# A change to a kernel

A Trainium2 kernel in raw Bass. Each change is traced through the code before it is run; then its result is given, and at the end why.

## The inputs

From the reference program:

~~~python
kernel_name = 'mk_vit_tower_d1_tok_img1024_r4_cdf952'
~~~

The reference program's inputs, by name, type and shape:

~~~text
x: float32 [16, 3, 256, 256]
L0_tok_scharr: float32 [2, 1, 3, 3]
L0_attn_W_dq: float32 [256, 64]
L0_attn_W_uq: float32 [64, 256]
L0_attn_W_dkv: float32 [256, 64]
L0_attn_W_uk: float32 [64, 256]
L0_attn_W_uv: float32 [64, 256]
L0_attn_W_o: float32 [256, 256]
L0_ffn_weight: float32 [256, 256]
~~~

## The kernel

This version passes the check below. Parts that the changes do not touch are left out, as marked.

~~~python
import concourse.bass as bass
from concourse import mybir
from contextlib import ExitStack
F32 = mybir.dt.float32
BF16 = mybir.dt.bfloat16
ALU = mybir.AluOpType
ACT = mybir.ActivationFunctionType
AX = mybir.AxisListType
P = 128
IMAGES = 16
CH = 3
S = 256
D = 256
T = S // P
DC = 64
H = 16
DK = D // H
GRAY = (0.2989, 0.587, 0.114)
EPS = 1e-5
TAPS = 3
FILTERS = 2
RB = 32
NB = S // RB
RI = RB + TAPS - 1
KC = TAPS * RI
W2 = D + 2
PARTS = 3
SLOTS = 2 * PARTS
SLOTS_OF_PART = (slice(0, 5, 4), slice(1, 6, 4), slice(2, 4))
PRODUCTS = 6
FROM_Q = ((0, 0), (1, 0), (0, 2))
FROM_K = ((4, 1), (4, 1), (3, 1))
KQ = PRODUCTS * DK
KM = KQ + PARTS
G = 4
NG = H // G
HALF = H // T
VW = 32
MASK = -3.0e38
SCALE = DK ** -0.5
def held(count):
    return max(count, 0) if isinstance(count, int) else count
class At:
    def __init__(self, j, u, off):
        self.n = 2 * j + (u + off)
        self.slot = (u + off) % 2
        self.turn = j + ((u + off) // 2 + 1)
        self.live = not isinstance(self.n, int) or 0 <= self.n < IMAGES
def steps(engine, step, ahead, behind, first=None, last=None):
    first = -ahead if first is None else first
    last = IMAGES - 1 + behind if last is None else last
    lo = (behind + 3) // 2 * 2
    hi = (IMAGES - ahead) // 2 * 2
    for k in range(first, lo):
        step(k // 2, k % 2)
    if last >= hi:
        with engine.Fori(lo // 2, hi // 2) as j:
            for u in range(2):
                step(j, u)
    for k in range(hi, last + 1):
        step(k // 2, k % 2)
def build(nc, x, scharr, w_dq, w_uq, w_dkv, w_uk, w_uv, w_o, w_ffn, out):
    gray_dram = nc.dram_tensor("gray_padded", [IMAGES, S + 2, W2], F32, kind="Internal").ap()
    parts_dram = nc.dram_tensor("qk_parts", [IMAGES, SLOTS, T, P, S], BF16, kind="Internal").ap()
    attn_dram = nc.dram_tensor("attn_scratch", [IMAGES, S, D], F32, kind="Internal").ap()
    with ExitStack() as ctx:
        def sb(name, shape, dt=F32):
            return ctx.enter_context(nc.sbuf_tensor(name, shape, dt))
        def sem(name):
            return ctx.enter_context(nc.semaphore(name))
# ... lines 71 to 74 left out
        cap_kq = sb("cap_kq", [P, P])
        band = sb("band", [P, FILTERS, RB])
        w_c = sb("w_c", [P, T, 2 * DC])
        w_q = sb("w_q", [P, T, DK, HALF])
        w_k = sb("w_k", [P, T, DK, HALF])
        w_v = sb("w_v", [P, D])
        w_out = sb("w_out", [P, T, D])
# ... lines 82 to 84 left out
        bank = ctx.enter_context(nc.psum_tensor("bank", [P, 8, 512], F32))
        shared = sb("shared", [P, 8192])
        x_sb = shared[:, 0:2 * CH * T * D].rearrange("p (s c t w) -> p s c t w", s=2, c=CH, t=T)
        rows = shared[:, 4096:8192].rearrange("p (s b w) -> p s b w", s=2, b=NB)
        gray = sb("gray", [P, 2, T, W2])
        edge = sb("edge", [P, T, FILTERS, D])
        stats = sb("stats", [P, T, 6])
        mv = sb("mv", [P, T, 2])
# ... lines 93 to 100 left out
        ps_xt = bank[:, 0, :].rearrange("p (c s) -> p c s", c=T)
        ps_edge = bank[:, 1:3, :].rearrange("p t (f w) -> p t f w", f=FILTERS)
        ps_c = bank[:, 3, 0:S]
        ps_qk = bank[:, 4:6, :].rearrange("p i (t s) -> p i t s", t=T)
# ... lines 105 to 108 left out
        neg_max = sb("neg_max", [P, T, H])
        max_rest = sb("max_rest", [P, T, HALF])
        max_parts = sb("max_parts", [P, T, PARTS, HALF], BF16)
        max_rows = sb("max_rows", [PARTS * HALF, S], BF16)
        probs = shared[:, 0:NG * G * (S + P)].rearrange("p (g h s) -> p g h s", g=NG, h=G)
        o_un = shared[:, NG * G * (S + P):].rearrange("p (s g q) -> p s g q", s=2, g=NG)
# ... lines 115 to 135 left out
        taps = neg_max[:, :, :].rearrange("p t h -> p (t h)")[:, 0:FILTERS * TAPS] \
            .rearrange("p (f y) -> p f y", f=FILTERS)
        diag = v_now[:, 0, 0, :, :].rearrange("p h d -> p (h d)")[:, 0:TAPS * RB] \
            .rearrange("p (y m) -> p y m", y=TAPS)
        zeros = v_now[:, 0, 1, :, :].rearrange("p h d -> p (h d)")[0:IMAGES, 0:W2]
        raw_q = v_now[:, 1, 0, :, :].rearrange("p h d -> p (h d)")[:, 0:D]
        raw_k = v_now[:, 1, 0, :, :].rearrange("p h d -> p (h d)")[:, D:2 * D]
# ... lines 143 to 145 left out
        ps_w = bank[:, 7, :].rearrange("p (c o) -> p c o", c=T)
        taps_in = sem("taps_in")
        ffn_in = sem("ffn_in")
        up_in = sem("up_in")
        weights_in = sem("weights_in")
        zeroed = sem("zeroed")
        edges_out = sem("edges_out")
        cleared = sem("cleared")
        drawn = sem("drawn")
        padded = sem("padded")
        band_step = sem("band_step")
# ... lines 157 to 165 left out
        gray_out = [sem(f"gray_out{i}") for i in range(2)]
        rows_in = [sem(f"rows_in{i}") for i in range(2)]
        parts_out = [sem(f"parts_out{i}") for i in range(2)]
        bordered = sem("bordered")
# ... lines 170 to 229 left out
        block = ctx.enter_context(nc.Block())
        @block.sync
        def _(sp):
            def load_x(a):
                sp.dma_start(x_sb[:, a.slot, :, :, :],
                             x[bass.ds(a.n, 1)].rearrange("a c (t p) w -> p (a c) t w", p=P)
                             ).then_inc(x_in[a.slot], 16)
            def front(j, u):
                later, ahead, done = At(j, u, 4), At(j, u, 2), At(j, u, -3)
                first = isinstance(ahead.n, int) and ahead.n == 0
                if done.live:
                    sp.wait_ge(part2_done, done.n + 1)
                    sp.sem_inc(passed[0])
                    sp.dma_start(parts_dram[bass.ds(done.n, 1)].rearrange("a c t p s -> p (a c t) s"),
                                 parts[:, done.slot, :, :, :].rearrange("p c t s -> p (c t) s")
                                 ).then_inc(parts_out[done.slot], 16)
                if ahead.live:
                    image = ahead.n * ((S + 2) * W2)
                    starts = [image + dx if isinstance(image, int) else sp.snap(image + dx)
                              for dx in range(TAPS)]
                    sp.wait_ge(gray_done, ahead.n + 1)
                    sp.sem_inc(passed[0])
                    sp.dma_start(gray_dram[bass.ds(ahead.n, 1), 1:S + 1, :]
                                 .rearrange("a (t p) w -> p (a t) w", p=P),
                                 gray[:, ahead.slot, :, :]).then_inc(gray_out[ahead.slot], 16)
                    if later.live and not first:
                        load_x(later)
                    sp.wait_ge(filters_done, held(T * (ahead.n - 1)))
                    sp.sem_inc(passed[0])
                    sp.wait_ge(gray_out[ahead.slot], 16 * ahead.turn)
                    sp.sem_inc(passed[0])
                    if isinstance(ahead.n, int) and ahead.n < 2:
                        sp.wait_ge(edges_out, 32)
                        sp.wait_ge(padded, 3)
                    for dx in range(TAPS):
                        sp.dma_start(rows[dx * RI:(dx + 1) * RI, ahead.slot, :, :],
                                     bass.AP(gray_dram.tensor, starts[dx],
                                             [[W2, RI], [RB * W2, NB], [1, D]])
                                     ).then_inc(rows_in[ahead.slot], 16)
                if first:
                    load_x(later)
            block_of_slot = T * P * S
            def load_operands(a, hf):
                image = a.n * (SLOTS * block_of_slot)
                for st, pairs in ((q_st, FROM_Q), (k_st, FROM_K)):
                    for i, (first, stride) in enumerate(pairs):
                        start = image + (first * block_of_slot + hf * P * S)
                        start = start if isinstance(start, int) else sp.snap(start)
                        sp.dma_start(st[i * 2 * DK:(i + 1) * 2 * DK, a.slot, hf * HALF:(hf + 1) * HALF, :],
                                     bass.AP(parts_dram.tensor, start,
                                             [[stride * block_of_slot, 2], [HALF * S, DK], [1, HALF * S]])
                                     ).then_inc(st_in[a.slot][hf], 16)
            def rows_of_max(a, hf):
                sp.wait_ge(mt_copied, 2 * a.n + hf + 1)
                sp.sem_inc(passed[0])
                sp.dma_start(q_st[KQ:KM, a.slot, hf * HALF:(hf + 1) * HALF, :],
                             max_rows[:, :]).then_inc(row_in[hf], 16)
            def attention(j, u):
                ahead, here, done, past = At(j, u, 1), At(j, u, 0), At(j, u, -1), At(j, u, -2)
                if done.live:
                    rows_of_max(done, 1)
                if ahead.live and not (isinstance(ahead.n, int) and ahead.n < 1):
                    sp.wait_ge(k1_done, held(NG * (ahead.n - 2) + 2))
                    sp.sem_inc(passed[0])
                    load_operands(ahead, 0)
                if here.live:
                    rows_of_max(here, 0)
                if ahead.live and not (isinstance(ahead.n, int) and ahead.n < 1):
                    sp.wait_ge(k1_done, held(NG * (ahead.n - 1)))
                    sp.sem_inc(passed[0])
                    load_operands(ahead, 1)
                if past.live:
                    sp.wait_ge(attn_done, T * (past.n + 1))
                    sp.dma_start(attn_dram[bass.ds(past.n, 1)].rearrange("a (t p) d -> p (a t) d", p=P),
                                 attn[:, :, :]).then_inc(attn_out, 16)
            def tail(j, u):
                ahead, done = At(j, u, 2), At(j, u, -1)
                if ahead.live:
                    sp.wait_ge(at_done, held(ahead.n - 1))
                    if isinstance(ahead.n, int):
                        sp.wait_ge(attn_out, 16 * IMAGES if ahead.n >= 2 else 16 * (ahead.n + 3))
                    sp.dma_start(a_sb[:, ahead.slot, :, :],
                                 attn_dram[bass.ds(ahead.n, 1)].rearrange("a (t p) d -> p (a t) d", p=P)
                                 ).then_inc(a_in[ahead.slot], 16)
                if done.live:
                    sp.wait_ge(z_done, done.n + 1)
                    sp.dma_start(out[bass.ds(done.n, 1)].rearrange("a (t p) d -> p (a t) d", p=P),
                                 z[:, done.slot, :, :]).then_inc(z_out[done.slot], 16)
            LAST_X = IMAGES - 3
            load_x(At(0, 0, 0))
            load_x(At(0, 1, 0))
            sp.wait_ge(padded, 1)
            for dx in range(TAPS):
                sp.dma_start(taps[dx * RI:(dx + 1) * RI, :, :].unsqueeze(3),
                             bass.AP(scharr.tensor, scharr.offset + dx,
                                     [[0, RI], [TAPS * TAPS, FILTERS], [TAPS, TAPS], [1, 1]]),
                             allow_slow_non_contiguous=True).then_inc(taps_in, 16)
            sp.wait_ge(zeroed, 1)
            for row in (0, S + 1):
                sp.dma_start(gray_dram[:, row, :], zeros).then_inc(edges_out, 16)
            front(-1, 0)
            sp.dma_start(raw_q[0:DC, :], w_uq).then_inc(up_in, 16)
            sp.dma_start(raw_k[DC:2 * DC, :], w_uk).then_inc(up_in, 16)
            sp.dma_start(w_c[:, :, 0:DC], w_dq.rearrange("(t p) c -> p t c", p=P)).then_inc(weights_in, 16)
            sp.dma_start(w_c[:, :, DC:2 * DC], w_dkv.rearrange("(t p) c -> p t c", p=P)).then_inc(weights_in, 16)
            sp.dma_start(w_v[DC:2 * DC, :], w_uv).then_inc(weights_in, 16)
            sp.dma_start(raw_w, w_ffn.rearrange("(t p) i -> p t i", p=P)).then_inc(ffn_in, 16)
            sp.dma_start(w_out[:, :, :], w_o.rearrange("(t p) n -> p t n", p=P)).then_inc(weights_in, 16)
            steps(sp, front, 4, 3, first=-1, last=LAST_X)
            sp.wait_ge(parts_out[0], 16)
            load_operands(At(0, 0, 0), 0)
            load_operands(At(0, 0, 0), 1)
            for k in range(LAST_X + 1, IMAGES + 3):
                front(k // 2, k % 2)
# ... lines 344 to 351 left out
            for s in range(2):
                sp.wait_ge(z_out[s], 16 * IMAGES // 2)
        @block.gpsimd
        def _(pool):
            pool.memset(neg_max[:, :, :], 0.0).then_inc(padded, 1)
            for s in range(2):
                pool.wait_ge(padded, s + 1)
                pool.memset(rows[96:P, s, :, :], 0.0).then_inc(padded, 1)
            pool.wait_ge(padded, 3)
            pool.memset(v_now[:, 0, :, :, :], 0.0).then_inc(zeroed, 1)
            pool.memset(gray[:, :, :, 0:1], 0.0)
            pool.memset(gray[:, :, :, W2 - 1:W2], 0.0).then_inc(bordered, 1)
            pool.memset(ident[:, :], 0.0).then_inc(cleared, 1)
            pool.memset(ident_bf[:, :], 0.0).then_inc(cleared, 1)
            pool.memset(mask_qk[:, :, :], 0.0).then_inc(cleared, 1)
            pool.memset(mask_kq[:, :, :], 0.0).then_inc(cleared, 1)
            pool.memset(cap_kq[:, :], -MASK).then_inc(cleared, 1)
            pool.wait_ge(zeroed, 1)
            for dx in range(TAPS):
                if dx:
                    pool.wait_ge(drawn, dx)
                pool.affine_select(out=diag, in_=diag, compare_op=ALU.not_equal, fill=1.0,
                                   base=-dx * RI, pattern=[[-1, TAPS], [-1, RB]],
                                   channel_multiplier=1).then_inc(drawn, 1)
            pool.wait_ge(cleared, 5)
            for m in (ident, ident_bf):
                pool.affine_select(out=m[:, :], in_=m[:, :], compare_op=ALU.not_equal, fill=1.0, base=0,
                                   pattern=[[-1, P]], channel_multiplier=1).then_inc(drawn, 1)
            pool.affine_select(out=mask_qk[:, :, :], in_=mask_qk[:, :, :], compare_op=ALU.is_ge, fill=MASK,
                               base=0, pattern=[[0, G], [-1, P]], channel_multiplier=1).then_inc(drawn, 1)
            pool.affine_select(out=mask_kq[:, :, :], in_=mask_kq[:, :, :], compare_op=ALU.is_ge, fill=MASK,
                               base=0, pattern=[[0, 2], [1, P]], channel_multiplier=-1).then_inc(drawn, 1)
            pool.affine_select(out=cap_kq[:, :], in_=cap_kq[:, :], compare_op=ALU.is_ge, fill=MASK,
                               base=0, pattern=[[1, P]], channel_multiplier=-1).then_inc(drawn, 1)
            pool.wait_ge(drawn, TAPS + 5)
            pool.memset(k_st[KQ:KM, :, :, :], 1.0).then_inc(ones_set, 1)
            pool.wait_ge(ones_set, 1)
            def front(j, u):
                done = At(j, u, -2)
                if done.live:
                    pool.wait_ge(part1_done, done.n + 1)
                    pool.tensor_tensor(parts[:, done.slot, SLOTS_OF_PART[2], :, :], rest[:, :, :, :],
                                       parts[:, done.slot, SLOTS_OF_PART[1], :, :],
                                       ALU.subtract).then_inc(part2_done, 1)
            def cut_max(a, hf):
                k = 2 * a.n + hf + 1
                heads = slice(hf * HALF, (hf + 1) * HALF)
                pool.wait_ge(max_hi_done, NG * a.n + 2 * hf + 2)
                pool.wait_ge(max_lo_done, NG * a.n + 2 * hf + 2)
                pool.wait_ge(mt_done, held(k - 1))
                pool.sem_inc(passed[1])
                pool.tensor_copy(max_parts[:, :, 0, :], neg_max[:, :, heads]).then_inc(cut[0], 1)
                pool.wait_ge(cut[0], k)
# ... lines 405 to 412 left out
            def attention(j, u):
# ... lines 414 to 416 left out
                if here.live:
# ... lines 418 to 420 left out
                    for t in range(T):
                        last = pool.tensor_copy(v_now[:, here.slot, t, :, 0:DK],
                                                v_all[:, bass.ds(here.n, 1), t, :]
                                                .rearrange("p a (h d) -> p (a h) d", d=DK))
                    last.then_inc(v_ready, 1)
            steps(pool, front, 0, 2)
            pool.wait_ge(band_ready, 1)
            pool.wait_ge(up_ready, 1)
            pool.wait_ge(edges_out, 32)
            pool.memset(v_now[:, :, :, :, DK:VW], 1.0).then_inc(ones_set, 1)
            pool.wait_ge(v_copied, IMAGES)
            pool.wait_ge(ones_set, 2)
            steps(pool, attention, 0, 1)
        @block.scalar
        def _(act):
            def front(j, u):
                ahead, here, done, past = At(j, u, 2), At(j, u, 0), At(j, u, -1), At(j, u, -2)
                if ahead.live:
                    act.wait_ge(x_in[ahead.slot], 16 * ahead.turn)
                    act.wait_ge(gray_out[ahead.slot], held(16 * (ahead.turn - 1)))
                    nc.scalar.activation(gray[:, ahead.slot, :, 1:D + 1], x_sb[:, ahead.slot, 0, :, :],
                                         ACT.Copy, scale=GRAY[0]).then_inc(red_done, 1)
                if here.live:
                    for t in range(T):
                        act.wait_ge(filters_done, T * here.n + t + 1)
                        act.wait_ge(h_done, held(T * (here.n - 1) + t + 1))
                        nc.scalar.activation(edge[:, t, :, :], ps_edge[:, t, :, :], ACT.Abs).then_inc(abs_done, 1)
                if done.live:
                    act.wait_ge(xt_done, done.n + 1)
                    nc.scalar.copy(xn_t[:, :, :], ps_xt).then_inc(xt_copied, 1)
                if here.live:
                    act.wait_ge(var_done, here.n + 1)
                    nc.scalar.activation(std[:, :], var[:, :], ACT.Sqrt).then_inc(std_done, 1)
                if past.live:
                    act.wait_ge(qk_done, past.n + 1)
                    act.wait_ge(parts_out[past.slot], held(16 * (past.turn - 1)))
                    nc.scalar.copy(parts[:, past.slot, SLOTS_OF_PART[0], :, :], ps_qk[:, :, :, :]
                                   ).then_inc(part0_done, 1)
                if done.live:
                    act.wait_ge(c_done, done.n + 1)
                    act.wait_ge(v_done, held(done.n - 1))
                    nc.scalar.copy(c_t[:, done.slot, :], ps_c).then_inc(c_copied, 1)
                if past.live:
                    act.wait_ge(v_done, past.n + 1)
                    nc.scalar.copy(v_all[:, bass.ds(past.n, 1), :, :].rearrange("p a t d -> p (a t) d"),
                                   ps_v).then_inc(v_copied, 1)
            def copy_max_rows(a, hf):
                act.wait_ge(mt_done, 2 * a.n + hf + 1)
                if hf:
                    act.wait_ge(row_in[0], 16 * (a.n + 1))
                else:
                    act.wait_ge(row_in[1], held(16 * a.n))
                nc.scalar.copy(max_rows[:, :], ps_mt[0:PARTS * HALF, 0:S]).then_inc(mt_copied, 1)
            def attention(j, u):
                here, done, past = At(j, u, 0), At(j, u, -1), At(j, u, -2)
                for g in range(NG):
# ... lines 477 to 486 left out
                    if done.live:
                        act.wait_ge(capped, at + 1)
                        nc.scalar.activation(probs[:, g, :, S:S + P], ps_k1, ACT.Exp,
                                             scale=SCALE).then_inc(exp1_done, 1)
                    late = done if g >= 2 else past
                    if late.live:
                        lg = (g - 2) % NG
# ... lines 494 to 505 left out
                    act.wait_ge(proj_done, held(ahead.n))
                    nc.scalar.copy(a_t[:, :, :], ps_at[ahead.slot]).then_inc(at_copied, 1)
                if here.live:
                    act.wait_ge(var2_done, here.n + 1)
                    nc.scalar.activation(std[:, :], var[:, :], ACT.Sqrt).then_inc(std2_done, 1)
            act.wait_ge(bordered, 1)
            steps(act, front, 2, 2)
            act.wait_ge(gray_done, IMAGES)
            act.wait_ge(filters_done, T * IMAGES)
            steps(act, attention, 0, 2)
            act.wait_ge(sign_ready, 1)
            steps(act, tail, 1, 1)
        @block.vector
        def _(dve):
            nc.vector.memset(raw_q[DC:2 * DC, :], 0.0)
            nc.vector.memset(raw_k[0:DC, :], 0.0)
            nc.vector.memset(w_v[0:DC, :], 0.0)
            def make_band():
                dve.wait_ge(taps_in, 3 * 16)
                dve.wait_ge(drawn, TAPS)
                done = 0
                for f in range(FILTERS):
                    nc.vector.tensor_scalar(band[:, f, :], diag[:, 0, :], taps[:, f, 0:1], None,
                                            ALU.mult).then_inc(band_step, 1)
                    done += 1
                    for dy in range(1, TAPS):
                        dve.wait_ge(band_step, done)
                        nc.vector.scalar_tensor_tensor(band[:, f, :], diag[:, dy, :], taps[:, f, dy:dy + 1],
                                                       band[:, f, :], ALU.mult, ALU.add).then_inc(band_step, 1)
                        done += 1
                dve.wait_ge(band_step, done)
                nc.vector.tensor_scalar(band[:, :, :], band[:, :, :], 0.5, None,
                                        ALU.mult).then_inc(band_ready, 1)
            def make_weights():
                dve.wait_ge(up_in, 2 * 16)
                for w, raw in ((w_q, raw_q), (w_k, raw_k)):
                    last = nc.vector.tensor_copy(w[:, :, :, :],
                                                 raw.rearrange("p (t h d) -> p t d h", t=T, d=DK))
                last.then_inc(up_ready, 1)
                dve.wait_ge(ffn_in, 16)
                nc.vector.tensor_scalar(above, raw_w, 0.0, None, ALU.is_gt).then_inc(compared, 1)
                dve.wait_ge(compared, 1)
                nc.vector.scalar_tensor_tensor(signs[:, :, :], raw_w, 0.0, above,
                                               ALU.is_lt, ALU.subtract).then_inc(compared, 1)
                dve.wait_ge(turned, 1)
                nc.vector.tensor_scalar(w_sign[:, :, :], ps_w, -1.0, None, ALU.mult).then_inc(sign_ready, 1)
            def front(j, u):
                ahead, here, past = At(j, u, 2), At(j, u, 0), At(j, u, -2)
                if ahead.live:
                    g = gray[:, ahead.slot, :, 1:D + 1]
                    dve.wait_ge(red_done, ahead.n + 1)
                    nc.vector.scalar_tensor_tensor(g, x_sb[:, ahead.slot, 1, :, :], GRAY[1], g,
                                                   ALU.mult, ALU.add).then_inc(green_done, 1)
                    dve.wait_ge(green_done, ahead.n + 1)
                    nc.vector.scalar_tensor_tensor(g, x_sb[:, ahead.slot, 2, :, :], GRAY[2], g,
                                                   ALU.mult, ALU.add).then_inc(gray_done, 1)
                if here.live:
                    for t in range(T):
                        dve.wait_ge(abs_done, T * here.n + t + 1)
                        nc.vector.tensor_tensor(
                            h_all[:, bass.ds(here.n, 1), t, :].rearrange("p a d -> p (a d)"),
                            edge[:, t, 0, :], edge[:, t, 1, :], ALU.add).then_inc(h_done, 1)
                    for t in range(T):
                        dve.wait_ge(h_done, T * here.n + t + 1)
                        dve.sem_inc(passed[2])
                        nc.vector.bn_stats(stats[:, t, :], h_all[:, bass.ds(here.n, 1), t, :]
                                           .rearrange("p a d -> p (a d)")).then_inc(stats_done, 1)
                    for t in range(T):
                        dve.wait_ge(stats_done, T * here.n + t + 1)
                        dve.sem_inc(passed[2])
                        nc.vector.bn_aggr(mv[:, t, :], stats[:, t, :]).then_inc(mv_done, 1)
                    dve.wait_ge(mv_done, T * (here.n + 1))
                    nc.vector.tensor_scalar(var[:, :], mv[:, :, 1], EPS, None, ALU.add).then_inc(var_done, 1)
                if here.live:
                    dve.wait_ge(std_done, here.n + 1)
                    nc.vector.reciprocal(rstd[:, :], std[:, :]).then_inc(rstd_done, 1)
                    dve.wait_ge(rstd_done, here.n + 1)
                    dve.wait_ge(xt_done, held(here.n))
                    for t in range(T):
                        nc.vector.tensor_scalar(xn[:, t, :], h_all[:, bass.ds(here.n, 1), t, :]
                                                .rearrange("p a d -> p (a d)"),
                                                mv[:, t, 0:1], rstd[:, t:t + 1],
                                                ALU.subtract, ALU.mult).then_inc(xn_done, 1)
                if past.live:
                    p0, p1 = (parts[:, past.slot, s, :, :] for s in SLOTS_OF_PART[:2])
                    dve.wait_ge(part0_done, past.n + 1)
                    dve.wait_ge(part2_done, held(past.n))
                    nc.vector.tensor_tensor(rest[:, :, :, :], ps_qk[:, :, :, :], p0,
                                            ALU.subtract).then_inc(rest_done, 1)
                    dve.wait_ge(rest_done, past.n + 1)
                    nc.vector.tensor_copy(p1, rest[:, :, :, :]).then_inc(part1_done, 1)
            def normalize(a, t):
                k = T * a.n + t + 1
                o = ps_m.rearrange("p (h d) -> p h d", d=VW)
                dve.wait_ge(ot_done, k)
                nc.vector.reciprocal(recip[:, t, :], o[:, :, DK]).then_inc(recip_done, 1)
                dve.wait_ge(recip_done, k)
                dve.wait_ge(attn_out, held(16 * a.n))
                nc.vector.tensor_tensor(attn[:, t, :].rearrange("p (h d) -> p h d", d=DK), o[:, :, 0:DK],
                                        recip[:, t, :].unsqueeze(2).to_broadcast([P, H, DK]),
                                        ALU.mult).then_inc(attn_done, 1)
            def attention(j, u):
                here, done, past = At(j, u, 0), At(j, u, -1), At(j, u, -2)
                for g in range(NG):
# ... lines 610 to 613 left out
                    if here.live:
# ... lines 615 to 617 left out
                        nc.vector.tensor_reduce(neg_max[:, 1, heads], ps_hi, AX.X, ALU.max,
                                                negate=True).then_inc(max_hi_done, 1)
                    if here.live:
                        dve.wait_ge(lo_done, at + 1)
                        nc.vector.tensor_reduce(neg_max[:, 0, heads], ps_lo, AX.X, ALU.max,
                                                negate=True).then_inc(max_lo_done, 1)
                    if done.live:
                        dve.wait_ge(k1_done, NG * done.n + g + 1)
                        nc.vector.tensor_tensor(ps_k1, ps_k1,
                                                cap_kq[:, :].unsqueeze(1).to_broadcast([P, G, P]),
                                                ALU.min).then_inc(capped, 1)
                    if g == 3 and past.live:
                        normalize(past, 1)
            def tail(j, u):
                here, done = At(j, u, 0), At(j, u, -1)
                if here.live:
                    dve.wait_ge(proj_done, here.n + 1)
                    dve.wait_ge(z_done, held(here.n - 1))
                    nc.vector.tensor_tensor(y[:, here.slot, :, :], ps_y[here.slot],
                                            h_all[:, bass.ds(here.n, 1), :, :]
                                            .rearrange("p a t d -> p (a t) d"), ALU.add).then_inc(y_done, 1)
                    dve.wait_ge(y_done, here.n + 1)
# ... lines 640 to 650 left out
                    dve.wait_ge(rstd2_done, here.n + 1)
                    dve.wait_ge(yt_done, held(here.n))
                    for t in range(T):
                        nc.vector.tensor_scalar(yn[:, t, :], y[:, here.slot, t, :],
                                                mv[:, t, 0:1], rstd[:, t:t + 1],
                                                ALU.subtract, ALU.mult).then_inc(yn_done, 1)
                if done.live:
                    dve.wait_ge(ffn_done, done.n + 1)
                    dve.wait_ge(z_out[done.slot], held(16 * (done.turn - 1)))
                    nc.vector.tensor_tensor(z[:, done.slot, :, :], ps_z[done.slot],
                                            y[:, done.slot, :, :], ALU.add).then_inc(z_done, 1)
            def front_step(j, u):
                front(j, u)
                if isinstance(j, int) and 2 * j + u == -2:
                    make_band()
                if isinstance(j, int) and 2 * j + u == -1:
                    make_weights()
            steps(dve, front_step, 2, 2)
            dve.wait_ge(drawn, TAPS + 5)
            steps(dve, attention, 0, 2)
            steps(dve, tail, 0, 1)
        @block.tensor
        def _(pe):
            def turn(dst, src, done):
                for c in range(T):
                    for t in range(T):
                        last = nc.tensor.transpose(dst[:, c, t * P:(t + 1) * P],
                                                   src[:, t, c * P:(c + 1) * P], ident[:, :])
                last.then_inc(done, 1)
            def filters(here, t):
                for f in range(FILTERS):
                    for b in range(P // RB):
                        last = nc.tensor.matmul(ps_edge[b * RB:(b + 1) * RB, t, f, :], band[:, f, :],
                                                rows[:, here.slot, t * (P // RB) + b, :],
                                                start=True, stop=True)
                last.then_inc(filters_done, 1)
            def front(j, u):
                here, done, past = At(j, u, 0), At(j, u, -1), At(j, u, -2)
                if here.live:
                    pe.wait_ge(rows_in[here.slot], 3 * 16 * here.turn)
                    for t in range(T):
                        pe.wait_ge(abs_done, held(T * (here.n - 1) + t + 1))
                        filters(here, t)
                if done.live:
                    pe.wait_ge(xn_done, T * (done.n + 1))
                    pe.wait_ge(xt_copied, held(done.n))
                    turn(ps_xt, xn, xt_done)
                if past.live:
                    pe.wait_ge(c_copied, past.n + 1)
                    pe.wait_ge(rest_done, held(past.n))
                    for i, w in enumerate((w_q, w_k)):
                        for t in range(T):
                            last = nc.tensor.matmul(ps_qk[:, i, t, :],
                                                    w[:, t, :, :].rearrange("p d h -> p (d h)"),
                                                    c_t[:, past.slot, :], start=True, stop=True)
                    last.then_inc(qk_done, 1)
                if done.live:
                    pe.wait_ge(xt_copied, done.n + 1)
                    for c in range(T):
                        last = nc.tensor.matmul(ps_c, w_c[:, c, :], xn_t[:, c, :],
                                                start=(c == 0), stop=(c == T - 1))
                    last.then_inc(c_done, 1)
                if past.live:
                    pe.wait_ge(v_copied, held(past.n))
                    for t in range(T):
                        last = nc.tensor.matmul(ps_v[:, t, :], c_t[:, past.slot, t * P:(t + 1) * P], w_v[:, :],
                                                start=True, stop=True)
                    last.then_inc(v_done, 1)
            two = G // 2
            def hi_scores(a, g):
# ... lines 721 to 723 left out
                if g % 2 == 0:
                    pe.wait_ge(st_in[a.slot][g // 2], PRODUCTS * 16 * a.turn)
                pe.wait_ge(max_hi_done, held(at))
                for b in range(2):
                    for i in range(two):
                        hh = g * G + b * two + i
                        nc.tensor.matmul(ps_hi[:, b * two + i, :], q[:, hh, P:S], k[:, hh, :],
                                         start=(i == 0), stop=False, skip_group_check=True)
                    last = nc.tensor.matmul(ps_hi[:, b * two:(b + 1) * two, P:S], ident_bf[:, :],
                                            mask_qk[:, 0:two, :], start=False, stop=True,
                                            skip_group_check=True)
                last.then_inc(hi_done, 1)
            def lo_scores(a, g):
                q = q_st[0:KQ, a.slot, :, :]
                k = k_st[0:KQ, a.slot, :, :]
                pe.wait_ge(max_lo_done, held(NG * a.n + g))
                for i in range(G):
                    hh = g * G + i
                    nc.tensor.matmul(ps_lo[:, i, :], q[:, hh, 0:P], k[:, hh, 0:P],
                                     start=(i == 0), stop=False, skip_group_check=True)
                nc.tensor.matmul(ps_lo[:, :, :], ident_bf[:, :], mask_qk[:, :, :], start=False, stop=True,
                                 skip_group_check=True).then_inc(lo_done, 1)
            def key_scores(a, g):
                at = NG * a.n + g
# ... lines 748 to 752 left out
                for b in range(2):
                    for i in range(two):
                        hh = g * G + b * two + i
                        nc.tensor.matmul(ps_k0[:, b * two + i, :], k[:, hh, 0:P], q[:, hh, :],
                                         start=(i == 0), stop=False, skip_group_check=True)
                    last = nc.tensor.matmul(ps_k0[:, b * two:(b + 1) * two, 0:P], ident_bf[:, :],
                                            mask_kq[:, :, :], start=False, stop=True,
                                            skip_group_check=True)
                last.then_inc(k0_done, 1)
                pe.wait_ge(exp1_done, held(at))
                for i in range(G):
                    hh = g * G + i
                    last = nc.tensor.matmul(ps_k1[:, i, :], k[:, hh, P:S], q[:, hh, P:S],
                                            start=True, stop=True)
                last.then_inc(k1_done, 1)
            def values(a, g):
# ... lines 769 to 773 left out
                for i in range(G):
                    nc.tensor.matmul(ps_o[i * VW:(i + 1) * VW, :], v_now[:, a.slot, 0, g * G + i, :],
                                     probs[:, g, i, 0:S], start=True, stop=False, skip_group_check=True)
                for i in range(G):
                    last = nc.tensor.matmul(ps_o[i * VW:(i + 1) * VW, P:S], v_now[:, a.slot, 1, g * G + i, :],
                                            probs[:, g, i, S:S + P], start=False, stop=True,
                                            skip_group_check=True)
                last.then_inc(o_done, 1)
            def turn_max(a, hf):
                pe.wait_ge(cut[3], 2 * a.n + hf + 1)
                pe.wait_ge(mt_copied, held(2 * a.n + hf))
                for t in range(T):
                    last = nc.tensor.transpose(ps_mt[0:PARTS * HALF, t * P:(t + 1) * P],
                                               max_parts[:, t, :, :].rearrange("p c h -> p (c h)"),
                                               ident_bf[:, :])
                last.then_inc(mt_done, 1)
            def turn_output(a, t):
                for g in range(NG):
                    last = nc.tensor.transpose(ps_m[:, g * P:(g + 1) * P],
                                               o_un[:, a.slot, g, t * P:(t + 1) * P], ident[:, :])
                last.then_inc(ot_done, 1)
            def attention(j, u):
                here, done, past = At(j, u, 0), At(j, u, -1), At(j, u, -2)
                for g in range(NG):
# ... lines 798 to 807 left out
                    if g == 3 and past.live:
                        pe.wait_ge(attn_done, T * past.n + 1)
                        turn_output(past, 1)
                    late = done if g >= 2 else past
                    if late.live:
                        values(late, (g - 2) % NG)
                    if g == 2 and past.live:
                        pe.wait_ge(mt_copied, 2 * (past.n + 2) + 1 if here.live else 2 * IMAGES)
                        pe.wait_ge(attn_done, held(T * past.n))
                        pe.wait_ge(o_copied, NG * (past.n + 1))
                        turn_output(past, 0)
            def product(dst, src_t, w, done):
                for t in range(T):
                    for c in range(T):
                        last = nc.tensor.matmul(dst[:, t, :], src_t[:, c, t * P:(t + 1) * P], w[:, c, :],
                                                start=(c == 0), stop=(c == T - 1))
                last.then_inc(done, 1)
            def tail(j, u):
                ahead, here, done = At(j, u, 1), At(j, u, 0), At(j, u, -1)
                if here.live:
                    pe.wait_ge(at_copied, here.n + 1)
                    pe.wait_ge(y_done, held(here.n - 1))
                    product(ps_y[here.slot], a_t, w_out, proj_done)
                if done.live:
                    pe.wait_ge(yn_done, T * (done.n + 1))
                    pe.wait_ge(yt_copied, held(done.n - 1))
                    turn(ps_yt[done.slot], yn, yt_done)
                if ahead.live:
                    pe.wait_ge(a_in[ahead.slot], 16 * ahead.turn)
                    pe.wait_ge(at_copied, held(ahead.n - 1))
                    turn(ps_at[ahead.slot], a_sb[:, ahead.slot, :, :], at_done)
                if done.live:
                    pe.wait_ge(yt_copied, done.n + 1)
                    pe.wait_ge(z_done, held(done.n - 1))
                    if isinstance(done.n, int) and done.n == 0:
                        pe.wait_ge(attn_done, T * IMAGES)
                    product(ps_z[done.slot], yn_t, w_sign, ffn_done)
            pe.wait_ge(drawn, TAPS + 5)
            pe.wait_ge(band_ready, 1)
            pe.wait_ge(compared, 2)
            turn(ps_w, signs, turned)
            pe.wait_ge(up_ready, 1)
            pe.wait_ge(weights_in, 4 * 16)
            steps(pe, front, 0, 2)
            pe.wait_ge(xt_copied, IMAGES)
            pe.wait_ge(abs_done, T * IMAGES)
            pe.wait_ge(c_copied, IMAGES)
            pe.wait_ge(ones_set, 1)
            pe.wait_ge(rest_done, IMAGES)
            pe.wait_ge(v_copied, IMAGES)
            pe.wait_ge(sign_ready, 1)
            steps(pe, attention, 0, 2)
            pe.wait_ge(max_lo_done, NG * IMAGES)
            pe.wait_ge(exp1_done, NG * IMAGES)
            pe.wait_ge(o_copied, NG * IMAGES)
            steps(pe, tail, 1, 1)
_INS = ['x', 'L0_tok_scharr', 'L0_attn_W_dq', 'L0_attn_W_uq', 'L0_attn_W_dkv', 'L0_attn_W_uk',
        'L0_attn_W_uv', 'L0_attn_W_o', 'L0_ffn_weight']
def kernel(**inputs):
# ... lines 867 to 872 left out
    for name in _INS:
        a = _np.ascontiguousarray(inputs[name])
        arrays[f"in_{name}"] = a
        args.append(nc.dram_tensor(f"in_{name}", a.shape, _mybir.dt.from_np(a.dtype), kind="ExternalInput").ap())
    out = nc.dram_tensor("out_dram", (IMAGES, S, D), F32, kind="ExternalOutput").ap()
# ... lines 878 to 881 left out
~~~

## The check

Each version is built for the chip and then run in the instruction-level simulator with its race detector on. The run must end, and the outputs must be finite and agree with the reference within bounds. A version can fail by a data race, a semaphore race, a deadlock, NaN or inf, wrong values, a read of memory that it has not written, or a refusal by the build. The simulator fills memory that was never written with NaN and refuses most reads of bytes that still belong to an earlier tile. The race detector takes semaphore waits and drains, with what follows from them, as order. Queue order serves between TensorE's matmuls and transposes, except in the row-tile case below; on another engine it does not order a compute instruction's write after an earlier compute instruction's read, whatever the distance. It also counts as data races, when nothing orders them, two engines on one PSUM bank and 32-partition quadrant, reads included; two matmuls from different row tiles of one tiling mode into one bank and quadrant; and two Pool instructions in which different Q7 cores both read or both write the same 16 partitions, the cores being counted from each operand's start partition. A wait on an engine's compute instruction covers its earlier compute instructions. Most reads of SBUF or PSUM bytes last written under another tensor's name are refused, padding included.

## Change 1, to the kernel above

~~~diff
--- before.py
+++ after.py
@@ -23,6 +23,8 @@
 NB = S // RB
 RI = RB + TAPS - 1
 KC = TAPS * RI
+FOOT = TAPS * RB
+ROW_LOADS = TAPS + RI - RB
 W2 = D + 2
 PARTS = 3
 SLOTS = 2 * PARTS
@@ -245,8 +247,10 @@
                                  ).then_inc(parts_out[done.slot], 16)
                 if ahead.live:
                     image = ahead.n * ((S + 2) * W2)
-                    starts = [image + dx if isinstance(image, int) else sp.snap(image + dx)
-                              for dx in range(TAPS)]
+                    tops = [image + dx if isinstance(image, int) else sp.snap(image + dx)
+                            for dx in range(TAPS)]
+                    feet = [image + r * W2 if isinstance(image, int) else sp.snap(image + r * W2)
+                            for r in range(RB, RI)]
                     sp.wait_ge(gray_done, ahead.n + 1)
                     sp.sem_inc(passed[0])
                     sp.dma_start(gray_dram[bass.ds(ahead.n, 1), 1:S + 1, :]
@@ -262,9 +266,14 @@
                         sp.wait_ge(edges_out, 32)
                         sp.wait_ge(padded, 3)
                     for dx in range(TAPS):
-                        sp.dma_start(rows[dx * RI:(dx + 1) * RI, ahead.slot, :, :],
-                                     bass.AP(gray_dram.tensor, starts[dx],
-                                             [[W2, RI], [RB * W2, NB], [1, D]])
+                        sp.dma_start(rows[dx * RB:(dx + 1) * RB, ahead.slot, :, :],
+                                     bass.AP(gray_dram.tensor, tops[dx],
+                                             [[W2, RB], [RB * W2, NB], [1, D]])
+                                     ).then_inc(rows_in[ahead.slot], 16)
+                    for r in range(RI - RB):
+                        sp.dma_start(rows[FOOT + r * TAPS:FOOT + (r + 1) * TAPS, ahead.slot, :, :],
+                                     bass.AP(gray_dram.tensor, feet[r],
+                                             [[1, TAPS], [RB * W2, NB], [1, D]])
                                      ).then_inc(rows_in[ahead.slot], 16)
                 if first:
                     load_x(later)
@@ -277,7 +286,7 @@
                         start = start if isinstance(start, int) else sp.snap(start)
                         sp.dma_start(st[i * 2 * DK:(i + 1) * 2 * DK, a.slot, hf * HALF:(hf + 1) * HALF, :],
                                      bass.AP(parts_dram.tensor, start,
-                                             [[stride * block_of_slot, 2], [HALF * S, DK], [1, HALF * S]])
+                                             [[HALF * S, DK], [stride * block_of_slot, 2], [1, HALF * S]])
                                      ).then_inc(st_in[a.slot][hf], 16)
             def rows_of_max(a, hf):
                 sp.wait_ge(mt_copied, 2 * a.n + hf + 1)
@@ -320,9 +329,14 @@
             load_x(At(0, 1, 0))
             sp.wait_ge(padded, 1)
             for dx in range(TAPS):
-                sp.dma_start(taps[dx * RI:(dx + 1) * RI, :, :].unsqueeze(3),
+                sp.dma_start(taps[dx * RB:(dx + 1) * RB, :, :].unsqueeze(3),
                              bass.AP(scharr.tensor, scharr.offset + dx,
-                                     [[0, RI], [TAPS * TAPS, FILTERS], [TAPS, TAPS], [1, 1]]),
+                                     [[0, RB], [TAPS * TAPS, FILTERS], [TAPS, TAPS], [1, 1]]),
+                             allow_slow_non_contiguous=True).then_inc(taps_in, 16)
+            for r in range(RI - RB):
+                sp.dma_start(taps[FOOT + r * TAPS:FOOT + (r + 1) * TAPS, :, :].unsqueeze(3),
+                             bass.AP(scharr.tensor, scharr.offset,
+                                     [[1, TAPS], [TAPS * TAPS, FILTERS], [TAPS, TAPS], [1, 1]]),
                              allow_slow_non_contiguous=True).then_inc(taps_in, 16)
             sp.wait_ge(zeroed, 1)
             for row in (0, S + 1):
@@ -367,13 +381,21 @@
             pool.memset(mask_kq[:, :, :], 0.0).then_inc(cleared, 1)
             pool.memset(cap_kq[:, :], -MASK).then_inc(cleared, 1)
             pool.wait_ge(zeroed, 1)
+            pool.wait_ge(cleared, 5)
             for dx in range(TAPS):
                 if dx:
                     pool.wait_ge(drawn, dx)
-                pool.affine_select(out=diag, in_=diag, compare_op=ALU.not_equal, fill=1.0,
-                                   base=-dx * RI, pattern=[[-1, TAPS], [-1, RB]],
+                top = diag[dx * RB:(dx + 1) * RB]
+                pool.affine_select(out=top, in_=top, compare_op=ALU.not_equal, fill=1.0,
+                                   base=0, pattern=[[-1, TAPS], [-1, RB]],
                                    channel_multiplier=1).then_inc(drawn, 1)
-            pool.wait_ge(cleared, 5)
+            for dx in range(TAPS):
+                pool.wait_ge(drawn, TAPS + dx)
+                foot = diag[FOOT:P]
+                pool.affine_select(out=foot, in_=foot, compare_op=ALU.not_equal, fill=1.0,
+                                   base=TAPS * RB - dx, pattern=[[-TAPS, TAPS], [-TAPS, RB]],
+                                   channel_multiplier=1).then_inc(drawn, 1)
+            pool.wait_ge(drawn, 2 * TAPS)
             for m in (ident, ident_bf):
                 pool.affine_select(out=m[:, :], in_=m[:, :], compare_op=ALU.not_equal, fill=1.0, base=0,
                                    pattern=[[-1, P]], channel_multiplier=1).then_inc(drawn, 1)
@@ -383,7 +405,7 @@
                                base=0, pattern=[[0, 2], [1, P]], channel_multiplier=-1).then_inc(drawn, 1)
             pool.affine_select(out=cap_kq[:, :], in_=cap_kq[:, :], compare_op=ALU.is_ge, fill=MASK,
                                base=0, pattern=[[1, P]], channel_multiplier=-1).then_inc(drawn, 1)
-            pool.wait_ge(drawn, TAPS + 5)
+            pool.wait_ge(drawn, 2 * TAPS + 5)
             pool.memset(k_st[KQ:KM, :, :, :], 1.0).then_inc(ones_set, 1)
             pool.wait_ge(ones_set, 1)
             def front(j, u):
@@ -521,8 +543,8 @@
             nc.vector.memset(raw_k[0:DC, :], 0.0)
             nc.vector.memset(w_v[0:DC, :], 0.0)
             def make_band():
-                dve.wait_ge(taps_in, 3 * 16)
-                dve.wait_ge(drawn, TAPS)
+                dve.wait_ge(taps_in, ROW_LOADS * 16)
+                dve.wait_ge(drawn, 2 * TAPS)
                 done = 0
                 for f in range(FILTERS):
                     nc.vector.tensor_scalar(band[:, f, :], diag[:, 0, :], taps[:, f, 0:1], None,
@@ -666,7 +688,7 @@
                 if isinstance(j, int) and 2 * j + u == -1:
                     make_weights()
             steps(dve, front_step, 2, 2)
-            dve.wait_ge(drawn, TAPS + 5)
+            dve.wait_ge(drawn, 2 * TAPS + 5)
             steps(dve, attention, 0, 2)
             steps(dve, tail, 0, 1)
         @block.tensor
@@ -687,7 +709,7 @@
             def front(j, u):
                 here, done, past = At(j, u, 0), At(j, u, -1), At(j, u, -2)
                 if here.live:
-                    pe.wait_ge(rows_in[here.slot], 3 * 16 * here.turn)
+                    pe.wait_ge(rows_in[here.slot], ROW_LOADS * 16 * here.turn)
                     for t in range(T):
                         pe.wait_ge(abs_done, held(T * (here.n - 1) + t + 1))
                         filters(here, t)
@@ -842,7 +864,7 @@
                     if isinstance(done.n, int) and done.n == 0:
                         pe.wait_ge(attn_done, T * IMAGES)
                     product(ps_z[done.slot], yn_t, w_sign, ffn_done)
-            pe.wait_ge(drawn, TAPS + 5)
+            pe.wait_ge(drawn, 2 * TAPS + 5)
             pe.wait_ge(band_ready, 1)
             pe.wait_ge(compared, 2)
             turn(ps_w, signs, turned)
~~~

### Trace

1. The hunks in order.
 - Constants: `FOOT = TAPS * RB` = 96; `ROW_LOADS = TAPS + RI - RB` = 3 + 34 - 32 = 5.
 - SP `front`: `starts` becomes `tops` (3 values) and `feet` (2 values).
 - The row loads into `rows`: three of 32 partitions, then two of 3 partitions, all incrementing `rows_in[slot]`.
 - `load_operands`: the source pattern over `parts_dram` swaps its first two dims; this fills `q_st` and `k_st`.
 - `taps` loads: three of 32 partitions, then two of 3; `taps_in`.
 - Pool: `wait_ge(cleared, 5)` moves up; `diag` is drawn by six selects rather than three; `drawn` counts grow by three.
 - Waits: `drawn` at TAPS + 5 becomes 2 * TAPS + 5 on Pool, DVE and PE; `make_band` takes 5 * 16 and 6; PE takes `ROW_LOADS * 16 * here.turn`.

2. Layout of `rows`. Formerly partition dx*34 + y held padded row 32b + y shifted by dx. Now p = dx*32 + y for y in 0..31, and p = 96 + 3r + dx for y = 32 + r with r in 0, 1. Top loads: `[[W2, RB], [RB * W2, NB], [1, D]]` from image + dx, giving y on partitions. Foot loads: `feet[0]` = image + 32*W2 with `[1, TAPS]` on partitions puts dx = 0, 1, 2 on 96..98; `feet[1]` = image + 33*W2 puts them on 99..101. All 102 (dx, y) pairs appear once, and the destinations do not overlap. The last foot element is row 33 + 7*32 = 257, column 2 + 255 = 257, inside the 258 by 258 image. In bounds.

3. Do the foot loads race with the zero fill of `rows[96:P]`? For images 0 and 1 SP takes `sp.wait_ge(padded, 3)` before any row load, and the second fill of `rows` is the increment that makes `padded` 3. `front(-1, 0)` gives image 0 and the step k = -1 gives image 1, so both slots pass that wait. Partitions 102..127 keep zeros. The edge rows 0 and 257 are covered by `sp.wait_ge(edges_out, 32)`, and the gray body by `gray_out[ahead.slot]` at 16 * turn, which precede the loads.

4. Reuse of a `rows` slot and the semaphore count. Image n overwrites the slot of n - 2. `sp.wait_ge(filters_done, held(T * (ahead.n - 1)))`: for n = 2 that is 2, meaning image 0's two filter passes; for n = 15 it is 28, images 0..13. PE's filters read the slot after `rows_in` at 80 * turn. Image 0: turn 1, 80, five DMAs of 16. Image 2: turn 2, 160. Image 14: turn 8, 640. The next five DMAs on a slot start only after PE has passed the previous wait, so no increment from a later image can meet an earlier threshold.

5. `taps`. A top partition reads scharr offset dx with `[9, 2], [3, 3]`, that is scharr[f, dy, dx]. A foot partition 96 + 3r + dx reads offset 0 with `[1, TAPS]`, again scharr[f, dy, dx]. Agrees with step 2. The zero fill of `neg_max` is ordered before all five by `sp.wait_ge(padded, 1)`. `make_band` waits 80, the total of five loads, so no partial count can satisfy it. The one-element last dim carries `allow_slow_non_contiguous=True` in the new loads too.

6. `diag` must be 1 where y = dy + m. Top select: operand starts at dx*32, so the channel index is y and the expression is y - dy - m; zero exactly there, where fill 1 applies. Foot select: the channel is q = 3r + dx', the expression 96 - dx + 3r + dx' - 3dy - 3m. It vanishes only when dx' = dx and 32 + r = dy + m. Since dy + m is at most 33, r is 0 or 1. Trial: q = 0, dx = 0, dy = 1, m = 31: 96 + 0 - 3 - 93 = 0, filled; y = 32 = 1 + 31, right. q = 5 (r = 1, dx = 2): needs dy + m = 33, dy = 2, m = 31: 94 + 5 - 6 - 93 = 0. For q of 6 or more, dy + m would be 34: never. Partitions 102..127 stay zero, so the band is zero there and multiplies zero rows.

7. Do the partial-partition Pool selects collide with other cores? `diag[32:64]` is served by cores 0 and 1, counted from its start, while the `v_now` fill covered those partitions with cores 2 and 3. `pool.wait_ge(zeroed, 1)` orders that. The Trainium skill warns that consecutive Pool instructions are not a barrier between cores and asks for a completion wait; the tops have `wait_ge(drawn, dx)` between them on disjoint partitions. The foots each rewrite 96..127 after `wait_ge(drawn, TAPS + dx)`: values 3, 4, 5, each the exact count finished so far. Then `wait_ge(drawn, 2 * TAPS)`. The later full-width `v_now[..., DK:VW]` fill by other cores comes after that wait and after `band_ready`. The operand starts 0, 32, 64, 96 are quadrant starts.

8. Is `drawn` still exact? Six selects reach 6; then two identities, `mask_qk`, `mask_kq` and `cap_kq` bring 11 = 2 * 3 + 5. DVE's wait at 6 cannot be met early by an identity select, because Pool waits for 6 before issuing those. Pool, DVE and PE wait 11. The moved `cleared` wait needs only five earlier Pool fills, so it blocks on nothing outside Pool; no cycle arises. The SP queue needs `zeroed` and `padded`, both issued earlier on Pool.

9. `load_operands`. Before, partition i*32 + c*16 + d; now i*32 + 2d + c. For q, i = 0 gives slots 0, 0; i = 1 gives 1, 1; i = 2 gives 0, 2. For k: 4, 5; 4, 5; 3, 4. Is the pairing kept? The same pattern and permutation is applied in the single loop over `((q_st, FROM_Q), (k_st, FROM_K))`, so partition p of both carries the same product and the same d. The scores contract over all of 0..95, visible as `q_st[0:KQ, ...]` in `lo_scores`, so the sum is unchanged but for fp32 order. `hi_scores` and `key_scores` are partly left out; the printed matmuls use the same q and k.

10. Shape of that DMA: the source is 16 x 2 x 2048, the destination 32 partitions x 8 x 256, both 65536 elements, in row order d then c. Address reach: slot 5, offset hf*32768 + 15*2048 + 2047 ends at the slot's last element. The zero stride of `(0, 0)` repeats a source only, which is allowed. Could the destination be split so that a later dim steps a partition? The skill says the chip takes partitions from dim 0 only, but the destination operand written here has dim 0 as all 32 partitions; how the builder pairs the shapes is not printed. The byte ranges and increments are as before, so `PRODUCTS * 16 * a.turn` still matches 6 DMAs per half.

11. `feet` in the loop are two more `sp.snap` values per step; `load_operands` already makes twelve per image in its loop, so register pressure is modest. No `starts` name remains in printed code. No printed line still uses the `RI` layout or the old `drawn` count.

12. Weighing: no fault followed. The riskiest new access is the foot loads and selects on partitions 96..127; `sp.wait_ge(padded, 3)` and `pool.wait_ge(drawn, TAPS + dx)` close them. A remaining doubt is how the builder lays out the reordered operand DMA. The forecast is a pass.

Verdict before the run: it passes the check (chance of passing: 86 in 100).

### Result

The version passed the check. It also gave the right result on a Trainium2 chip.

## Why change 1 passed

A near version failed with a data race:

~~~text
RaceCondition: Serialization hazard (Pool instruction with Q7 core 2 writing SBUF partitions 32-47 then Pool instruction with Q7 core 0 writing SBUF partitions 32-47): the earlier instruction is Pool instruction #15 and engine Pool is only synchronized with Pool instructions through #8 when the current instruction issues; two Q7 cores both reading, or both writing, the same 16 SBUF partitions at the same time can corrupt data and hang the Pool engine (seen on trn2 hardware). Make the Pool engine wait for the earlier instruction's completion before it issues the current one.
Earlier instruction:
[cut]
~~~

From that version to this one:

~~~diff
--- before.py
+++ after.py
@@ -382,5 +382,8 @@
             pool.memset(cap_kq[:, :], -MASK).then_inc(cleared, 1)
             pool.wait_ge(zeroed, 1)
+            pool.wait_ge(cleared, 5)
             for dx in range(TAPS):
+                if dx:
+                    pool.wait_ge(drawn, dx)
                 top = diag[dx * RB:(dx + 1) * RB]
                 pool.affine_select(out=top, in_=top, compare_op=ALU.not_equal, fill=1.0,
@@ -388,11 +391,10 @@
                                    channel_multiplier=1).then_inc(drawn, 1)
             for dx in range(TAPS):
-                if dx:
-                    pool.wait_ge(drawn, TAPS + dx)
+                pool.wait_ge(drawn, TAPS + dx)
                 foot = diag[FOOT:P]
                 pool.affine_select(out=foot, in_=foot, compare_op=ALU.not_equal, fill=1.0,
                                    base=TAPS * RB - dx, pattern=[[-TAPS, TAPS], [-TAPS, RB]],
                                    channel_multiplier=1).then_inc(drawn, 1)
-            pool.wait_ge(cleared, 5)
+            pool.wait_ge(drawn, 2 * TAPS)
             for m in (ident, ident_bf):
                 pool.affine_select(out=m[:, :], in_=m[:, :], compare_op=ALU.not_equal, fill=1.0, base=0,
~~~

The fragile place is the change from selects over the whole of `diag`, which starts at partition 0, to selects on slices. By the check's rule the Q7 cores count from the operand's start, so on `diag[32:64]` core 0 writes partitions 32-47, where core 2 writes in a full-width fill. The deciding rule, in the message, is that two cores writing the same 16 partitions need a completion wait between them. The GPSIMD page says that consecutive Pool instructions are no barrier and asks for a wait where one reads what another core wrote; it does not state the rule for two writes.

The near version had `pool.wait_ge(zeroed, 1)` but not `pool.wait_ge(cleared, 5)` before the selects, nor `pool.wait_ge(drawn, dx)` between the top selects. The message's pair is core 2 then core 0 on 32-47, Pool synchronized only through #8. Counting printed Pool instructions and waits, with the `v_now` fill as #8, #15 is likely the `cap_kq` fill; the later one is likely the select at dx = 1.

Here `pool.wait_ge(cleared, 5)` stands before the loop and covers the `gray` borders, identities, masks and `cap_kq`. Since a wait covers the engine's earlier instructions, `pool.wait_ge(drawn, dx)` also covers these fills for dx = 1 and 2, and the select at dx = 0 starts at partition 0, where the cores match; neither wait was tried alone. For the opposite direction, `pool.wait_ge(drawn, 2 * TAPS)` orders the foot selects, core 0 on 96-111, before the identity selects, core 6 there; dropping that wait alone was not run. Before the change every `diag` select started at 0, so cores matched and this hazard asked for no wait against those fills.

The trace in hindsight. The forecast was right. Step 7 decided it by asking about Q7 cores, but named only the `v_now` fill, ordered by `zeroed`; the five `cleared` fills and two `gray` fills also lay ahead of the selects. Step 8 met the moved `cleared` wait and weighed it only for a cycle, so it was never given its purpose against those fills, and step 12 omits it. Step 7 likewise saw `wait_ge(drawn, dx)` only as a wait between the tops, not as one that also covers the fills.

Step 6 is false in "For q of 6 or more, dy + m would be 34": q = 6 needs 34, q = 9 needs 35; its "never" holds. Step 9 leaned on partly left-out score functions. The result settles step 10's doubt about how the builder pairs the reordered operand DMA.

To carry over. When a Pool operand is cut to start at another partition, recount which Q7 core serves each 16 partitions and find a completion wait or an explicit drain against every earlier and later Pool access of those partitions by a different core in which both write or both read, whatever its tensor.
